# Edge-attribute segment sums spread over the four PE column groups and folded together in the stacking matmul

A Trainium2 kernel in raw Bass, reviewed for correctness before it was run.

## The reference

~~~python
import numpy as np
import jax
import jax.numpy as jnp
def _softmax(x, axis=-1):
    return jax.nn.softmax(x, axis=axis)
def _gelu(x):
    return jax.nn.gelu(x, approximate=True)
def _silu(x):
    return jax.nn.silu(x)
def _sigmoid(x):
    return jax.nn.sigmoid(x)
def _layernorm(x, axis=-1, eps=1e-05):
    m = jnp.mean(x, axis=axis, keepdims=True)
    v = jnp.var(x, axis=axis, keepdims=True)
    return (x - m) / jnp.sqrt(v + eps)
def _scatter_add(tgt, idx, src, axis=0):
    return tgt.at[idx].add(src)
def _segment_sum(src, seg, n):
    return jax.ops.segment_sum(src, seg, n)
kernel_name = 'mk_gnn_preln_d1_gnn_r32_9c816e'
def setup_inputs(seed: int=0):
    np.random.seed(seed)
    _w = jnp.asarray
    def _rec_inputs():
        import jax
        import jax.numpy as jnp
        _gk = jax.random.key(seed)
        x = -0.0003713 + 1 * jax.random.normal(jax.random.fold_in(_gk, 1), (3125, 128), jnp.float32)
        _s = jax.random.randint(jax.random.fold_in(_gk, 2), (50000,), 0, 3125, jnp.int32)
        _d = jax.random.randint(jax.random.fold_in(_gk, 3), (50000,), 0, 3125, jnp.int32)
        _loop = jnp.arange(3125, dtype=jnp.int32)
        src = jnp.concatenate([_s, _d, _loop])
        dst = jnp.concatenate([_d, _s, _loop])
        _o = jnp.argsort(dst, stable=True)
        src = src[_o]
        dst = dst[_o]
        edge_attr_16 = jax.random.uniform(jax.random.fold_in(_gk, 11), (103125, 16), jnp.float32, 0.0, 1)
        return (x, src, dst, edge_attr_16)
    x, src, dst, edge_attr_16 = _rec_inputs()
    def _L0_gnn_setup():
        import jax, jax.numpy as jnp
        import numpy as np
        N_NODES = 3125
        N_EDGES = 50000
        EMB = 128
        EDGE_F = 16
        BN_EPS = 1e-05
        def _gin_conv(x, src, dst, edge_attr, w1, b1, bn_w, bn_b, w2, b2, ew, eb):
            edge_emb = edge_attr @ ew.T + eb
            n = x.shape[0]
            agg_x = jax.ops.segment_sum(x[src], dst, num_segments=n) + x
            agg_e = jax.ops.segment_sum(edge_emb, dst, num_segments=n) + eb
            h = jnp.concatenate([agg_x, agg_e], axis=1)
            h = h @ w1.T + b1
            mean = jnp.mean(h, axis=0)
            var = jnp.mean((h - mean) ** 2, axis=0)
            h = (h - mean) * jax.lax.rsqrt(var + BN_EPS) * bn_w + bn_b
            h = jax.nn.relu(h)
            return h @ w2.T + b2
        key = jax.random.key(seed)
        ks = jax.random.split(key, 12)
        s = 0.05
        x = jax.random.normal(ks[0], (N_NODES, EMB), jnp.float32)
        edge_attr = jax.random.uniform(ks[1], (N_EDGES, EDGE_F), jnp.float32)
        edge_index = jax.random.randint(ks[2], (2, N_EDGES), 0, N_NODES, jnp.int32)
        W1 = jax.random.normal(ks[3], (5, 2 * EMB, 2 * EMB), jnp.float32) * s
        B1 = jax.random.normal(ks[4], (5, 2 * EMB), jnp.float32) * s
        BNW = jax.random.uniform(ks[5], (5, 2 * EMB), jnp.float32, 0.5, 1.5)
        BNB = jax.random.normal(ks[6], (5, 2 * EMB), jnp.float32) * s
        W2 = jax.random.normal(ks[7], (5, EMB, 2 * EMB), jnp.float32) * s
        B2 = jax.random.normal(ks[8], (5, EMB), jnp.float32) * s
        EW = jax.random.normal(ks[9], (5, EMB, EDGE_F), jnp.float32) * s
        EB = jax.random.normal(ks[10], (5, EMB), jnp.float32) * s
        return {'x': x, 'edge_attr': edge_attr, 'W1': W1, 'B1': B1, 'BNW': BNW, 'BNB': BNB, 'W2': W2, 'B2': B2, 'EW': EW, 'EB': EB, 'edge_index': edge_index}
    _L0_gnn_all = _L0_gnn_setup()
    _L0_gnn_in = {k: v for k, v in _L0_gnn_all.items() if k in ('W1', 'B1', 'BNW', 'BNB', 'W2', 'B2', 'EW', 'EB')}
    del _L0_gnn_all
    return {'x': x, 'src': src, 'dst': dst, 'edge_attr_16': edge_attr_16, 'L0_gnn_W1': _L0_gnn_in['W1'], 'L0_gnn_B1': _L0_gnn_in['B1'], 'L0_gnn_BNW': _L0_gnn_in['BNW'], 'L0_gnn_BNB': _L0_gnn_in['BNB'], 'L0_gnn_W2': _L0_gnn_in['W2'], 'L0_gnn_B2': _L0_gnn_in['B2'], 'L0_gnn_EW': _L0_gnn_in['EW'], 'L0_gnn_EB': _L0_gnn_in['EB']}
def reference(x, src, dst, edge_attr_16, L0_gnn_W1, L0_gnn_B1, L0_gnn_BNW, L0_gnn_BNB, L0_gnn_W2, L0_gnn_B2, L0_gnn_EW, L0_gnn_EB):
    import jax
    import jax.numpy as jnp
    def _L0_gnn_ref(x, edge_attr, W1, B1, BNW, BNB, W2, B2, EW, EB, edge_index):
        import jax, jax.numpy as jnp
        import numpy as np
        N_NODES = 3125
        N_EDGES = 50000
        EMB = 128
        EDGE_F = 16
        BN_EPS = 1e-05
        def _gin_conv(x, src, dst, edge_attr, w1, b1, bn_w, bn_b, w2, b2, ew, eb):
            edge_emb = edge_attr @ ew.T + eb
            n = x.shape[0]
            agg_x = jax.ops.segment_sum(x[src], dst, num_segments=n) + x
            agg_e = jax.ops.segment_sum(edge_emb, dst, num_segments=n) + eb
            h = jnp.concatenate([agg_x, agg_e], axis=1)
            h = h @ w1.T + b1
            mean = jnp.mean(h, axis=0)
            var = jnp.mean((h - mean) ** 2, axis=0)
            h = (h - mean) * jax.lax.rsqrt(var + BN_EPS) * bn_w + bn_b
            h = jax.nn.relu(h)
            return h @ w2.T + b2
        src, dst = (edge_index[0], edge_index[1])
        h = x
        for l in range(5):
            h = _gin_conv(h, src, dst, edge_attr, W1[l], B1[l], BNW[l], BNB[l], W2[l], B2[l], EW[l], EB[l])
            if l < 4:
                h = jax.nn.relu(h)
        return h
    edge_index = jnp.stack([src, dst])
    h = jnp.maximum(_layernorm(x, axis=-1), 0.0)
    x = x + _L0_gnn_ref(h, edge_attr_16, L0_gnn_W1, L0_gnn_B1, L0_gnn_BNW, L0_gnn_BNB, L0_gnn_W2, L0_gnn_B2, L0_gnn_EW, L0_gnn_EB, edge_index)
    return x
_drawn_inputs = setup_inputs
def setup_inputs(seed=0):
    import zlib
    import numpy as np
    out = dict(_drawn_inputs(seed))
    spreads = {}
    factors = {}
    for name, (base, spread) in spreads.items():
        noise = np.random.default_rng([zlib.crc32(name.encode()), seed]).standard_normal(out[name].shape)
        drawn = base * np.exp(spread * noise) if base else spread * noise
        out[name] = jnp.asarray(drawn.astype(out[name].dtype))
    for name, factor in factors.items():
        out[name] = (out[name] * factor).astype(out[name].dtype)
    return out
~~~

## The kernel before

This version passed the check below.

Parts that the change does not touch are left out, as marked.

~~~python
import concourse.bass as bass
from concourse import mybir
from contextlib import ExitStack
P = 128
N_NODES, D = 3125, 128
N_EDGES, EDGE_F = 103125, 16
HID = 2 * D
LAYERS = 5
EPS = 1e-5
NODE_TILES = -(-N_NODES // P)
LAST_ROWS = N_NODES - (NODE_TILES - 1) * P
REC = 1 + EDGE_F
GW = 3
SG = 6
SC = SG * GW
COLS = 25 * 7 * SC
STRIPS = COLS // SC
GROUPS = COLS // GW
CHUNKS = 7
CW = COLS // CHUNKS
CSTRIPS = CW // SC
WIN_G = P
WIN = 2 * P
STEP = 8
AW = NODE_TILES * GW
AP = AW + 1
SLOTS = 2
DST_SLOTS = 2
CNT_BANKS = 3
FIRSTS = -(-N_EDGES // WIN) - 1
LIN = (FIRSTS + 1) * WIN
PAIRS = LIN + WIN
FAR = 1 << 20
STRIPS0, GB = 10, 126
BLOCK0 = STRIPS0 * SG
BLOCKS = 1 + -(-(GROUPS - BLOCK0) // GB)
KEYG = BLOCK0 + (BLOCKS - 1) * GB
CHUNK_GROUPS = GROUPS // CHUNKS
OV = 2
KEYS = KEYG + OV * CHUNKS
ROW_TILES = 33
RUN = 11
TILES = ROW_TILES * NODE_TILES
STEPS = -(-(-(-N_EDGES // P)) // RUN)
DW = 40
LEAD = 6
ATTR_PARTS = ((0, 2), (2, 4), (4, 9), (9, 16), (16, 25))
DST_ROWS = (13, 12)
ORDER = -(-N_EDGES // P)
SELF_TILE = TILES
BATCH = 5
PAD_TILES = TILES + NODE_TILES
BATCHES = PAD_TILES // BATCH
UNITS = -(-NODE_TILES // 4)
UW = 4 * P
TERMS = 6
SK = TERMS * REC
PIECES = 2
UPPER = 64
LW = 504
WIDTHS = [min(LW, N_NODES - c * LW) for c in range(CHUNKS)]
WARM_START, WARM_TAIL, WARM_FLAG, WARM_NORM = 45, 4, 4, 15
LN_SCALE = 1024.0
TOP = 2.0 ** 14
ALU = mybir.AluOpType
ACT = mybir.ActivationFunctionType
F32, BF16, FP16, I32 = mybir.dt.float32, mybir.dt.bfloat16, mybir.dt.float16, mybir.dt.int32
AX = mybir.AxisListType
W1A, W2T, B1, BNW, BNB, B2 = 0, 256, 512, 514, 516, 518
WP_COLS = 646
W1B, EWB = 0, 256
MP_COLS = 256 + SK
PLUS1, S_A, S_B, M_A, M_B, EPSC, ZERO, STACK = 0, 1, 2, 3, 4, 5, 6, 8
C_COLS = STACK + SK
ds = bass.ds
STAGE, DST_AT, TAB_AT, X_AT, ATTR_AT = 616, 1640, 1706, 1772, 2028
SUMS_AT, SQUARES_AT, SHIFT_AT, NORM_AT = 7, 20, 34, 36
PICK_AT, OV_KEYS_AT, CHECK_AT = 32, 45, 74
PAIR = 2
OV_AT = (56, 60, 74, 98, 124, 148, 170)
SPARE_ROWS, LO_AT = 6, 2250
AGG0_AT, AGG0_SPAN = 68, 106
class Steps:
    def __init__(self, engine, sem, base=0):
        self.engine, self.sem, self.base, self.n = engine, sem, base, 0
    def then(self, ins):
        self.n += 1
        ins.then_inc(self.sem, 1)
        self.engine.wait_ge(self.sem, self.base + self.n)
# ... lines 90 to 123 left out
def gin_program(nc, x, first, dst_lin, pair_lin, order, dst_win, src, dst, attr, consts, wpack, mpack, out, rest_dram, starts, picks):
    assert COLS % CHUNKS == 0 and CW % SC == 0 and CHUNKS % 2 == 1 and UNITS % 2 == 1
    assert SG * AW <= 512 and PAD_TILES % BATCH == 0 and TILES * P >= N_EDGES and STEPS * RUN <= TILES
    with ExitStack() as whole:
        def sem(name):
            return whole.enter_context(nc.semaphore(name))
        def sb(ctx, name, shape, dt):
            return ctx.enter_context(nc.sbuf_tensor(name, shape, dt))
        banks = [whole.enter_context(nc.psum_tensor(f"bank{i}", [P, 512], F32)) for i in range(8)]
# ... lines 133 to 171 left out
        with ExitStack() as ctx:
# ... lines 173 to 185 left out
            ones = sb(ctx, "ones", [P, 1], F32)
            mt0 = sb(ctx, "edge_weights_f0", [SK, HID], F32)
            top = sb(ctx, "largest_excess", [CHUNKS, 8], F32)
            picked = sb(ctx, "picked", [CHUNKS, 5, OV], I32)
            pick_f = sb(ctx, "picked_start_and_first", [CHUNKS, 2, OV], F32)
            ov_col = sb(ctx, "picked_columns", [1, CHUNKS * OV], I32)
            pick_j, pick_col, pick_i = picked[:, 0, :], picked[:, 1, :], picked[:, 2, :]
            h1_words = h1[:, 0, :].bitcast(BF16)
            def carver():
                cut = [0]
                def carve(n, dt=BF16):
                    a = cut[0]
                    cut[0] += n if dt == BF16 else 2 * n
                    assert cut[0] <= 2 * (COLS - MP_COLS)
                    v = h1_words[:, a:cut[0]]
                    return v if dt == BF16 else v.bitcast(dt)
                return carve
            carve = carver()
            lo_oh = [carve(PAIR * SG * P), h1[:, 1, LO_AT:LO_AT + PAIR * SG * P // 2].bitcast(BF16)]
            a_oh = [carve(PAIR * SG * AP) for _ in range(SLOTS)]
            key_lo = carve(KEYS * 2).rearrange("p (g t) -> p g t", t=2)
            sums = agg0[0:REC, 0:CW]
            at = CW
            dst_oh = agg0[:, at:at + DST_SLOTS * RUN * DW].rearrange("p (b x) -> p b x", b=DST_SLOTS)
            at += DST_SLOTS * RUN * DW
            piece = agg0[0:SK, at:at + CW // 2].bitcast(BF16)
            at += CW // 2
            iota_d = agg0[:, at:at + DW]
            assert at + DW <= 4 * CW and LO_AT >= 5 * CW
            at = LO_AT + PAIR * SG * P // 2
            ov_st = agg0[:, at:at + OV * AW // 2].bitcast(BF16)
            assert at + OV * AW // 2 <= COLS
            words = adj_t[:, :].bitcast(I32).rearrange("p (k w) -> p k w", k=NODE_TILES)
            wordsf = adj_t[:, :].bitcast(F32).rearrange("p (k w) -> p k w", k=NODE_TILES)
            n_ov, n_gr, o0 = OV * WIN_G, CHUNK_GROUPS, ATTR_AT // 2
            def spare(k, a, n, view=wordsf):
                return view[0:CHUNKS, k, o0 + a:o0 + a + n]
# ... lines 223 to 227 left out
            ov_a = adj[0:CHUNKS, SPARE_ROWS - 1, ATTR_AT + n_ov:ATTR_AT + 2 * n_ov]
            assert OV == 2 and 3 * n_gr <= ROW_TILES * REC and 2 * n_ov <= ROW_TILES * REC
            s0 = STAGE // 2
            def pair_st(b):
# ... lines 232 to 312 left out
            s_ov = sem("overflow_added")
            cnt_ps, att_ps, stack_ps, agg0_ps = banks[0:CNT_BANKS], banks[3:5], banks[5], banks[6:8]
            def out_view(u):
                return adj[:, :, ds(u * SC, SC)].rearrange("p k (g m) -> p k g m", g=SG)
            def bank_view(b):
                return cnt_ps[b][:, 0:SG * AW].rearrange("p (g k m) -> p k g m", g=SG, m=GW)
            def equal(out, values, key, n, j):
                pairs = values[:, 0:n].rearrange("p (c t) -> p c t", t=2)
                return nc.vector.tensor_tensor(out.rearrange("p (j c t) -> p j c t", j=j, t=2),
                                               pairs.unsqueeze(1).to_broadcast([P, j, n // 2, 2]),
                                               key.unsqueeze(2).to_broadcast([P, j, n // 2, 2]), ALU.is_equal)
            def agg0_products(k, c, bank, stop):
                for s in pieces_of(k):
                    last = nc.tensor.matmul(bank[:, 0:CW], hp[:, k, s, :], adj[:, k, ds(c * CW, CW)],
                                            start=(k == 0 and s == 0), stop=stop and s == pieces_of(k)[-1])
                return last
            def stack(w):
                return nc.tensor.matmul(stack_ps[0:SK, 0:w], cst[0:REC, STACK:STACK + SK], sums[:, 0:w],
                                        start=True, stop=True, skip_group_check=True)
            def take_off(diag, w):
                return nc.tensor.matmul(stack_ps[0:SK, 0:w], diag[:, :], piece[:, 0:w], start=False, stop=True,
                                        skip_group_check=True)
            def stacked_out(out, w):
                return nc.scalar.activation(out, stack_ps[0:SK, 0:w], ACT.Identity, bias=cst[0:SK, PLUS1:PLUS1 + 1])
            with nc.Block() as block:
                @block.sync
                def _(sp):
                    sp.dma_start(first_i, first.partition_broadcast(P)).then_inc(s_first, 16)
                    at = 0
                    for h in range(2):
                        n = DST_ROWS[h] * ROW_TILES
                        sp.dma_start(dst_st(h), dst_win[:, at:at + n]).then_inc(s_dst, 16)
                        at += n
                    def attr_rows(m):
                        a, b = ATTR_PARTS[m]
                        sp.dma_start(attr_i[:, a:b, :],
                                     attr[:, a * ROW_TILES * REC:b * ROW_TILES * REC].rearrange(
                                         "p (k x) -> p k x", k=b - a)).then_inc(s_attr[m], 16)
                    attr_rows(0)
                    sp.dma_start(cst[:, :], consts).then_inc(l_c, 16)
                    sp.wait_ge(s_row[0], 16)
                    attr_rows(1)
# ... lines 355 to 390 left out
                def _(pool):
# ... lines 392 to 430 left out
                    def add_overflow(c):
# ... lines 432 to 436 left out
                        for i, col in enumerate(cols):
                            nc.gpsimd.tensor_tensor(adj[:, :, ds(col, GW)], adj[:, :, ds(col, GW)],
                                                    ov_st[:, i * AW:(i + 1) * AW].rearrange("p (k m) -> p k m", m=GW),
                                                    ALU.add).then_inc(s_ov, 1)
                    nc.gpsimd.iota(tab.rearrange("p k (r q) -> p k r q", r=3), [[P, NODE_TILES], [43, 3], [4, RUN]],
                                   base=-17, channel_multiplier=0,
# ... lines 443 to 465 left out
                def _(dve):
                    V = nc.vector
# ... lines 468 to 482 left out
                    def block_starts(b):
# ... lines 484 to 487 left out
                        V.scalar_tensor_tensor(start_i[0:n, b:b + 1], count1[0:n, b:b + 1], float(WIN),
                                               count2[0:n, b:b + 1], ALU.mult, ALU.add).then_inc(s_start, 1)
                    def make_keys(pair, hi, rel, lo, a, firsts):
                        V.tensor_scalar(hi, pair[:, :, 0], 7, 3, ALU.logical_shift_right, ALU.logical_shift_left)
                        for cut, first_dst in firsts:
                            last = V.tensor_scalar(rel[:, cut], pair[:, cut, 1], first_dst, -1.0, ALU.subtract, ALU.max)
                        steps.then(last)
                        V.scalar_tensor_tensor(lo, hi, -float(P // STEP), pair[:, :, 0], ALU.mult, ALU.add).then_inc(s_key, 1)
                        V.scalar_tensor_tensor(a, rel, float(GW), hi, ALU.min, ALU.add).then_inc(s_key, 1)
                    def keys(b):
                        dve.wait_ge(s_pair[b], 16)
                        make_keys(pair_st(b).rearrange("p (e c) -> p e c", c=2), hi_st(b), rel_st(b), lo_st(b), a_st(b),
                                  [(slice(0, WIN_G), thr[0:in_block(b), b:b + 1])])
                    def pick_overfull():
# ... lines 502 to 518 left out
                        V.tensor_scalar(pick_col, pick_j, float(GW), thr[0:CHUNKS, BLOCKS:BLOCKS + 1], ALU.mult,
                                        ALU.add).then_inc(s_pick, 1)
                    def overflow_keys():
                        for i in range(OV):
# ... lines 523 to 558 left out
                    for u in range(STRIPS):
# ... lines 560 to 604 left out
                        if u == CHECK_AT + 3:
                            steps.then(V.tensor_scalar(bad[:, 1:2], off[:, :], float(DW), None, ALU.is_ge))
                            steps.then(V.tensor_reduce(off[:, :], at_least[:, :], AX.X, ALU.min))
                            steps.then(V.tensor_scalar(bad[:, 0:1], off[:, :], 0.0, None, ALU.is_lt))
                            V.tensor_reduce(bad[:, 4:5], bad[:, 0:4], AX.X, ALU.add).then_inc(s_bad, 1)
                        if u == CHECK_AT + 8:
                            dve.wait_ge(s_all, 1)
                            V.tensor_scalar(flag[:, :], stack_ps[0:1, 0:1], 0.5, None, ALU.is_ge).then_inc(s_flag, 1)
                    dve.wait_ge(l_wp, 16)
                    w1 = wp[:, W1A:W1A + HID]
# ... lines 615 to 618 left out
                def _(pe):
# ... lines 620 to 635 left out
                    def counts(n, batch, first, tiles, own=None):
# ... lines 637 to 641 left out
                        for g in range(tiles):
                            last = nc.tensor.matmul(cnt_ps[n % CNT_BANKS][:, g * AW:(g + 1) * AW], lo[:, g * P:(g + 1) * P],
                                                    a[:, g * AP:g * AP + AW], start=(g == 0), stop=True,
                                                    skip_group_check=True)
                        if own is not None:
                            to = cnt_ps[n % CNT_BANKS][:, 0:SG * AW].rearrange("p (g k m) -> p g k m", g=SG, m=GW)
                            for k in range(own * SC // P, min((own * SC + SC - 1) // P, NODE_TILES - 1) + 1):
                                at = SC + own * SC - k * P
                                last = nc.tensor.matmul(to[:, :, k, :], ident, ident_pad[:, at:at + SC], start=False, stop=True,
                                                        skip_group_check=True)
                        last.then_inc(s_cnt, 1)
                    def attr_step(i):
                        pe.wait_ge(s_doh, i + 1)
                        k = i // 3
                        for m, (a, _) in enumerate(ATTR_PARTS):
                            if i == 3 * a:
                                pe.wait_ge(s_attr[m], 16)
                        for q in range(RUN):
                            t = (i % 3) * RUN + q
                            c0 = window_of(i, q)
                            for c in range(CHUNKS):
                                a, b = max(c0, c * CW), min(c0 + DW, (c + 1) * CW)
                                if a >= b:
                                    continue
                                opens = c not in begun
                                if opens:
                                    begun.add(c)
                                    if c >= 2:
                                        pe.wait_ge(s_sums, c - 1)
                                last = nc.tensor.matmul(att_ps[c % 2][0:REC, a - c * CW:b - c * CW],
                                                        attr_i[:, k, t * REC:(t + 1) * REC],
                                                        dst_oh[:, i % DST_SLOTS, q * DW + a - c0:q * DW + b - c0],
                                                        start=opens, stop=True, skip_group_check=True)
                        last.then_inc(s_step, 1)
                        for c in range(CHUNKS):
                            if i == last_step(c):
                                pe.sem_inc(s_att, 1)
                    begun = set()
                    pe.wait_ge(s_ident, 1)
                    pe.wait_ge(s_iota, 1)
                    for n in range(WARM_START):
                        nc.tensor.matmul(agg0_ps[1][:, 0:P], iota_lo[:, :], iota_lo[:, :], start=True, stop=True)
                    for i in range(LEAD):
                        attr_step(i)
                    transposes(0)
                    for u in range(STRIPS):
# ... lines 688 to 698 left out
                        for c in range(CHUNKS):
                            if u == step_strip(last_step(c)) + 2:
                                pe.wait_ge(s_sums, c + 1)
                                if c >= 1:
                                    pe.wait_ge(s_s6, c)
                                stack(CW).then_inc(s_stk, 1)
                            if u == step_strip(last_step(c)) + 4:
                                pe.wait_ge(s_diag_m, 1)
# ... lines 707 to 711 left out
                        if u == CHECK_AT + 6:
                            pe.wait_ge(s_bad, 1)
                            pe.wait_ge(s_s6, CHUNKS)
                            nc.tensor.matmul(stack_ps[0:1, 0:1], bad[:, 4:5], ones[:, :], start=True, stop=True,
                                             skip_group_check=True).then_inc(s_all, 1)
                        for c, k in agg0_steps(u):
                            if k == 0:
# ... lines 719 to 729 left out
                    pe.wait_ge(s_flag, 1)
                    edge_weight_product(pe, stack_ps).then_inc(m_ps, 1)
                    pe.wait_ge(s_ov, OV * CHUNKS)
                    pe.wait_ge(s_agg0_ev, c - 1)
# ... lines 734 to 741 left out
                def _(act):
                    def keys_out(b):
                        act.wait_ge(s_tr, b + 1)
                        for n, out in enumerate((key_lo, key_a)):
                            if b < BLOCKS:
                                src_ps = agg0_ps[b % 2][:, n * GB:n * GB + in_block(b)]
                                nc.scalar.activation(out[:, base_of(b):base_of(b) + in_block(b)],
                                                     src_ps.unsqueeze(2).to_broadcast([P, in_block(b), 2]),
                                                     ACT.Copy).then_inc(s_kout, 1)
                            else:
                                src_ps = agg0_ps[b % 2][:, n * GB:n * GB + OV * CHUNKS].rearrange("p (i c) -> p c i", i=OV)
                                nc.scalar.activation(out[:, KEYG:KEYG + OV * CHUNKS].rearrange("p (c i) t -> p c i t", i=OV),
                                                     src_ps.unsqueeze(3).to_broadcast([P, CHUNKS, OV, 2]),
                                                     ACT.Copy).then_inc(s_kout, 1)
                    def normalise(k):
                        nc.scalar.activation(x_st[:, k, :], x_st[:, k, :], ACT.Relu, bias=ln_shift[:, k:k + 1],
                                             scale=ln_rstd[:, k:k + 1]).then_inc(s_y, 1)
                    def high_piece(i):
                        act.wait_ge(s_y, min(4 * i + 4, NODE_TILES))
                        nc.scalar.activation(units(hp, i)[:, :, 0, :], units(x_st, i), ACT.Copy).then_inc(s_hi, 1)
                    def chunk_out(c):
                        act.wait_ge(s_agg0, c + 1)
                        if c == 5:
                            act.wait_ge(s_cnt, strip_at(STRIPS - 1) + 1)
                        nc.scalar.activation(agg0[:, c * CW:(c + 1) * CW], agg0_ps[c % 2][:, 0:CW],
                                             ACT.Copy).then_inc(s_agg0_ev, 1)
                    keys_out(0)
                    for u in range(STRIPS):
                        for c in range(CHUNKS):
                            if u == OV_AT[c]:
# ... lines 772 to 775 left out
                                nc.scalar.activation(ov_st, cnt_ps[n % CNT_BANKS][:, 0:OV * AW],
                                                     ACT.Copy).then_inc(s_ev, 1)
                        n = strip_at(u)
                        act.wait_ge(s_cnt, n + 1)
                        nc.scalar.activation(out_view(u), bank_view(n % CNT_BANKS), ACT.Copy).then_inc(s_ev, 1)
                        for b in range(1, BLOCKS):
                            if u == keys_strip(b) + 1:
                                keys_out(b)
                        if u == OV_KEYS_AT + 1:
                            keys_out(BLOCKS)
                        for c in range(CHUNKS):
                            at = u - step_strip(last_step(c))
                            if at == 1:
                                act.wait_ge(s_att, c + 1)
                                if c >= 1:
                                    act.wait_ge(s_stk, 3 * c - 2)
                                nc.scalar.activation(sums, att_ps[c % 2][0:REC, 0:CW], ACT.Copy).then_inc(s_sums, 1)
                            if at == 3:
                                if c == 0:
                                    act.wait_ge(l_c, 16)
                                act.wait_ge(s_stk, 3 * c + 1)
                                stacked_out(piece, CW).then_inc(s_pc, 1)
                            if at == 5:
                                act.wait_ge(s_stk, 3 * c + 2)
                                stacked_out(piece, CW).then_inc(s_pc, 1)
                            if at == 7:
                                act.wait_ge(s_stk, 3 * c + 3)
                                stacked_out(s6[:, c * CW:(c + 1) * CW], CW).then_inc(s_s6, 1)
                        for k in ln_tiles(u, SUMS_AT):
                            if k == 0:
                                act.wait_ge(s_x, 32)
                            nc.scalar.activation(x_st[:, k, :], x_st[:, k, :], ACT.Copy, accum_out=ln_sum[:, k:k + 1]
                                                 ).then_inc(s_sum, 1)
                            if k == NODE_TILES - 1:
                                act.wait_ge(s_sum, NODE_TILES)
                                nc.scalar.activation(ln_minus, ln_sum, ACT.Copy, scale=-1.0 / D).then_inc(s_minus, 1)
                        for k in ln_tiles(u, SQUARES_AT):
                            if k == 0:
# ... lines 814 to 866 left out
            GCHAIN = 3
            with nc.If(general > 0):
                with nc.Block() as block:
                    @block.sync
                    def _(sp):
                        def load(t):
                            sp.dma_start(g_src, src[:, ds(t * BATCH, BATCH)]).then_inc(s_gw, 16)
                            sp.dma_start(g_d, dst[:, ds(t * BATCH, BATCH)]).then_inc(s_gw, 16)
                            sp.dma_start(g_attr, attr[:, ds(t * (BATCH * REC), BATCH * REC)]).then_inc(s_gw, 16)
                        with sp.Fori(0, STRIPS) as u:
                            load(0)
# ... lines 878 to 883 left out
                        sp.wait_ge(s_gst, 16 * STRIPS)
                        sp.wait_ge(s_gev, STRIPS)
                        last_rest = rest_dram[:, (NODE_TILES - 1) * COLS:NODE_TILES * COLS]
                        sp.dma_start(last_rest[UPPER:UPPER + LAST_ROWS, :], last_rest[0:LAST_ROWS, :]).then_inc(s_gcopy, 16)
# ... lines 888 to 903 left out
                    def _(dve):
                        V = nc.vector
                        dve.wait_ge(s_gset, 1)
                        with dve.Fori(0, STRIPS) as u:
                            with dve.Fori(0, BATCHES) as t:
# ... lines 909 to 928 left out
                                dve.wait_ge(s_gcnt, u * BATCHES + t + 1)
                            V.tensor_scalar(g_first, g_first, float(SC), None, ALU.add).then_inc(s_gnext, 1)
                            dve.wait_ge(s_gev, u + 1)
                            for g in range(SG):
                                last = V.tensor_tensor(
# ... lines 934 to 939 left out
                    def _(pe):
                        def batch(u, t):
                            pe.wait_ge(s_goh, u * BATCHES + t + 1)
                            for g in range(SG):
                                for j in range(BATCH):
                                    n = g * BATCH + j
                                    nc.tensor.matmul(cnt_ps[0][:, g * AW:(g + 1) * AW], g_lo[:, j * P:(j + 1) * P],
                                                     g_a[:, n * AP:n * AP + AW], start=False, stop=True,
                                                     skip_group_check=True)
                            for j in range(BATCH):
                                last = nc.tensor.matmul(att_ps[0][0:REC, 0:SC], g_attr[:, j * REC:(j + 1) * REC],
                                                        g_dst[:, j * SC:(j + 1) * SC], start=False, stop=True,
                                                        skip_group_check=True)
                            last.then_inc(s_gcnt, 1)
                        pe.wait_ge(s_gset, 1)
                        with pe.Fori(0, STRIPS) as u:
                            nc.tensor.matmul(cnt_ps[0][:, 0:SG * AW], g_zero[:, 0:P], g_zero[:, 0:SG * AW], start=True, stop=True,
                                             skip_group_check=True)
                            nc.tensor.matmul(att_ps[0][:, 0:SC], g_zero[:, 0:P], g_zero[:, 0:SC], start=True, stop=True,
                                             skip_group_check=True)
                            with pe.Fori(0, BATCHES) as t:
                                batch(u, t)
                            pe.wait_ge(s_gev, u + 1)
                            stack(SC).then_inc(s_gstack, 1)
                            pe.wait_ge(s_gpc, 2 * u + 1)
                            take_off(diag_a, SC).then_inc(s_gstack, 1)
                            pe.wait_ge(s_gpc, 2 * u + 2)
                            take_off(diag_b, SC).then_inc(s_gstack, 1)
                            pe.wait_ge(s_grest, u + 1)
                            pe.wait_ge(s_gs6, u + 1)
                        pe.wait_ge(s_gcopy, 32)
                        pe.sem_inc(s_gfree, 1)
                        with pe.Fori(0, CHUNKS) as c:
                            nc.tensor.matmul(agg0_ps[0][:, 0:CW], g_zero[:, 0:P], g_zero[:, 0:CW], start=True, stop=True,
                                             skip_group_check=True)
                            def both(k, moving):
                                for s in pieces_of(0):
                                    last = nc.tensor.matmul(agg0_ps[0][:, 0:CW], hp[:, ds(k, 1), s, :].rearrange("p a f -> p (a f)"), moving,
                                                            start=False, stop=True, skip_group_check=True)
                                return last
                            def single(moving):
                                return nc.tensor.matmul(agg0_ps[0][:, 0:CW], hp[:, NODE_TILES - 1, 0, :], moving,
                                                        start=False, stop=True, skip_group_check=True)
                            with pe.Fori(0, NODE_TILES - 1) as k:
                                both(k, adj[:, ds(k, 1), ds(c * CW, CW)].rearrange("p a c -> p (a c)"))
                                pe.wait_ge(s_gload, (c * NODE_TILES + k + 1) * 16)
                                both(k, rest_view(0, CW)).then_inc(s_gfree, 1)
                            single(adj[:, NODE_TILES - 1, ds(c * CW, CW)])
                            pe.wait_ge(s_gload, (c + 1) * (NODE_TILES * 16))
                            single(rest_view(0, CW)).then_inc(s_gfree, 1)
                            pe.wait_ge(s_gfree, (c + 1) * NODE_TILES + 1)
                            nc.tensor.sem_inc(s_gagg, 1)
                            pe.wait_ge(s_gagg_ev, c + 1)
                    @block.scalar
                    def _(act):
                        with act.Fori(0, STRIPS) as u:
                            act.wait_ge(s_gcnt, (u + 1) * BATCHES)
                            nc.scalar.activation(out_view(u), bank_view(0), ACT.Copy)
                            nc.scalar.activation(sums[:, 0:SC], att_ps[0][0:REC, 0:SC], ACT.Copy).then_inc(s_gev, 1)
                            act.wait_ge(s_gstack, 3 * u + 1)
                            stacked_out(piece[:, 0:SC], SC).then_inc(s_gpc, 1)
                            act.wait_ge(s_gstack, 3 * u + 2)
                            stacked_out(piece[:, 0:SC], SC).then_inc(s_gpc, 1)
                            act.wait_ge(s_gstack, 3 * u + 3)
                            stacked_out(s6[:, ds(u * SC, SC)], SC).then_inc(s_gs6, 1)
                        with act.Fori(0, CHUNKS) as c:
                            act.wait_ge(s_gagg, c + 1)
                            nc.scalar.activation(agg0[:, ds(c * CW, CW)], agg0_ps[0][:, 0:CW], ACT.Copy).then_inc(s_gagg_ev, 1)
        with ExitStack() as ctx:
            aggT = sb(ctx, "aggT", [P, LW], F32)
            uw = sb(ctx, "bound_parts", [P, HID], F32)
            mt = uw[0:SK, :]
            row = sb(ctx, "bound_row", [P, 4, D], F32)
            ones = sb(ctx, "ones2", [P, P], F32)
# ... lines 1014 to 1047 left out
            BN_STEPS = 4
            WSTEPS, M_STEPS = 16, 4
# ... lines 1050 to 1068 left out
            with nc.Block() as block:
# ... lines 1070 to 1196 left out
                def _(act):
                    def evac_agg(l, c, b, final):
# ... lines 1199 to 1202 left out
                        if c == CHUNKS - 1 and not final:
                            act.wait_ge(w2_scaled, l + 1)
                        nc.scalar.activation(sums_of(c), agg_ps[b][:, 0:WIDTHS[c]], ACT.Copy).then_inc(agg_ev, 1)
                    def evac_h1(l, c, b):
                        for h in range(2):
# ... lines 1208 to 1219 left out
                    def normalise(l, final):
                        act.wait_ge(mv_done, l + 1)
                        nc.scalar.activation(sd[:, :], mv[:, :, 1], ACT.Sqrt, bias=cst[:, EPSC:EPSC + 1]).then_inc(sd_done, 1)
                        act.wait_ge(bn_ready, l + 1)
                        for u in range(UNITS + 2):
# ... lines 1225 to 1247 left out
                def _(dve):
                    V = nc.vector
# ... lines 1250 to 1287 left out
                    def scale_back(l, steps):
                        steps.then(V.tensor_scalar(row[:, 3, :], row[:, 2, :], 1.0 / TOP, None, ALU.mult))
                        steps.then(V.tensor_tensor(row[:, 1, :], row[:, 3, :], ident[:, :], ALU.mult))
                        V.tensor_reduce(inv[:, 0:1], row[:, 1, :], AX.X, ALU.add).then_inc(w2_scaled, 1)
                    def statistics(l, c, b, last=False):
                        cols = WIDTHS[c]
                        for h in range(2):
                            dve.wait_ge(w1_done, (l * CHUNKS + c) * 2 + h + 1)
                            V.bn_stats(stats[:, h, ds(c * 6, 6)], w1_ps[b][h][:, 0:cols]
                                       ).then_inc(st_last if last and h == 1 else st_done, 1)
                    def bn(l):
                        statistics(l, CHUNKS - 1, 0, True)
# ... lines 1300 to 1317 left out
                    def add_bias(l, u):
                        k, r = tiles_of(u), rows_of(u)
                        dve.wait_ge(w2_done, l * UNITS + u + 1)
                        V.tensor_tensor(unit_view(0, u), w2_view(u),
                                        wp[0:r, B2:B2 + D].unsqueeze(1).to_broadcast([r, k, D]), ALU.add).then_inc(t_done, 1)
                    def low_piece(l, u):
                        dve.wait_ge(hi_done, l * UNITS + u + 1)
# ... lines 1325 to 1327 left out
                    def residual(l, u):
                        k, r = tiles_of(u), rows_of(u)
                        dve.wait_ge(t_done, l * UNITS + u + 1)
                        V.tensor_tensor(unit_view(1, u), unit_view(0, u), x_res[0:r, 4 * u:4 * u + k, :],
                                        ALU.add).then_inc(o_done, 1)
                    def layer(l, final):
                        steps = weights(l, final)
# ... lines 1335 to 1352 left out
def kernel(x, src, dst, edge_attr_16, L0_gnn_W1, L0_gnn_B1, L0_gnn_BNW, L0_gnn_BNB, L0_gnn_W2, L0_gnn_B2,
# ... lines 1354 to 1378 left out
    first = np.ascontiguousarray(dst_lin[WIN::WIN].reshape(1, FIRSTS))
    w1, w2 = np.asarray(L0_gnn_W1), np.asarray(L0_gnn_W2)
    ew, eb = np.asarray(L0_gnn_EW), np.asarray(L0_gnn_EB)
    wpack = np.zeros((LAYERS, P, WP_COLS), np.float32)
    wpack[:, :, W1A:W1A + HID] = w1[:, :, :D].transpose(0, 2, 1)
    wpack[:, :, W2T:W2T + HID] = w2.transpose(0, 2, 1).reshape(LAYERS, 2, P, D).transpose(0, 2, 1, 3).reshape(LAYERS, P, HID)
    for at, v in ((B1, L0_gnn_B1), (BNW, L0_gnn_BNW), (BNB, L0_gnn_BNB)):
        wpack[:, :, at:at + 2] = np.asarray(v).reshape(LAYERS, 2, P).transpose(0, 2, 1)
    wpack[:, :, B2:B2 + D] = np.asarray(L0_gnn_B2)[:, None, :]
    mpack = np.zeros((LAYERS, P, MP_COLS), np.float32)
    mpack[:, :, W1B:W1B + HID] = w1[:, :, D:].transpose(0, 2, 1)
    for t in range(TERMS):
        mpack[:, :, EWB + t * REC] = eb
        mpack[:, :, EWB + t * REC + 1:EWB + (t + 1) * REC] = ew
    consts = np.zeros((P, C_COLS), np.float32)
    for t, (s_piece, m_piece) in enumerate(((0, 0), (0, 1), (0, 2), (1, 0), (1, 1), (2, 0))):
        rows = slice(t * REC, (t + 1) * REC)
        consts[t * REC, PLUS1] = 1.0
        consts[rows, S_A] = -1.0 if s_piece >= 1 else 0.0
        consts[rows, S_B] = -1.0 if s_piece >= 2 else 0.0
        consts[rows, M_A] = -1.0 if m_piece >= 1 else 0.0
        consts[rows, M_B] = -1.0 if m_piece >= 2 else 0.0
        consts[0:REC, STACK + t * REC:STACK + (t + 1) * REC] = np.eye(REC)
    consts[:, EPSC] = EPS
    arrays = {
        "x": np.ascontiguousarray(x), "first": first, "dst_lin": dst_lin, "pair": pair, "order": order,
        "dst_win": dst_win,
        "src": by_tile(src, 0, np.arange(N_NODES)),
        "dst": by_tile(dst, -1, np.arange(N_NODES)), "attr": attr, "consts": consts, "wpack": wpack, "mpack": mpack,
    }
    nc = bacc.Bacc("TRN2", target_bir_lowering=False, num_devices=1)
    ins = [nc.dram_tensor(n, a.shape, mybir.dt.from_np(a.dtype), kind="ExternalInput").ap() for n, a in arrays.items()]
    out = nc.dram_tensor("out", (N_NODES, D), F32, kind="ExternalOutput").ap()
    def scratch(name, shape, dt):
        return nc.dram_tensor(name, shape, dt, kind="Internal").ap()
    gin_program(nc, *ins, out, scratch("rest_dram", (P, NODE_TILES * COLS), BF16),
                scratch("starts", (KEYG,), I32), scratch("picks", (OV * CHUNKS,), I32))
    r = run_bass_kernel_spmd(nc, [arrays], core_ids=[0])
    return r.results[0]["out"]
~~~

## The change

The edge-attribute sums use only 17 output columns of the PE array, so consecutive edge tiles are dealt round-robin to four 32-column groups, each accumulating in its own PSUM quadrant of the chunk's bank. One ScalarE copy then evacuates the whole bank. The stacking matmul contracts over all 128 partitions with the identity repeated at partitions 0, 32, 64 and 96, so the four partial sums are added at no extra cost. The general fallback path keeps the single-group form through `stack_general`.

~~~diff
--- before.py
+++ after.py
@@ -70,8 +70,10 @@
 WP_COLS = 646
 W1B, EWB = 0, 256
 MP_COLS = 256 + SK
 PLUS1, S_A, S_B, M_A, M_B, EPSC, ZERO, STACK = 0, 1, 2, 3, 4, 5, 6, 8
+GROUP_COLS = 32
+COL_GROUPS = P // GROUP_COLS
 C_COLS = STACK + SK
 ds = bass.ds
 STAGE, DST_AT, TAB_AT, X_AT, ATTR_AT = 616, 1640, 1706, 1772, 2028
 SUMS_AT, SQUARES_AT, SHIFT_AT, NORM_AT = 7, 20, 34, 36
@@ -203,9 +205,9 @@
             carve = carver()
             lo_oh = [carve(PAIR * SG * P), h1[:, 1, LO_AT:LO_AT + PAIR * SG * P // 2].bitcast(BF16)]
             a_oh = [carve(PAIR * SG * AP) for _ in range(SLOTS)]
             key_lo = carve(KEYS * 2).rearrange("p (g t) -> p g t", t=2)
-            sums = agg0[0:REC, 0:CW]
+            sums = agg0[:, 0:CW]
             at = CW
             dst_oh = agg0[:, at:at + DST_SLOTS * RUN * DW].rearrange("p (b x) -> p b x", b=DST_SLOTS)
             at += DST_SLOTS * RUN * DW
             piece = agg0[0:SK, at:at + CW // 2].bitcast(BF16)
@@ -326,9 +328,12 @@
                     last = nc.tensor.matmul(bank[:, 0:CW], hp[:, k, s, :], adj[:, k, ds(c * CW, CW)],
                                             start=(k == 0 and s == 0), stop=stop and s == pieces_of(k)[-1])
                 return last
             def stack(w):
-                return nc.tensor.matmul(stack_ps[0:SK, 0:w], cst[0:REC, STACK:STACK + SK], sums[:, 0:w],
+                return nc.tensor.matmul(stack_ps[0:SK, 0:w], cst[:, STACK:STACK + SK], sums[:, 0:w],
+                                        start=True, stop=True, skip_group_check=True)
+            def stack_general(w):
+                return nc.tensor.matmul(stack_ps[0:SK, 0:w], cst[0:REC, STACK:STACK + SK], sums[0:REC, 0:w],
                                         start=True, stop=True, skip_group_check=True)
             def take_off(diag, w):
                 return nc.tensor.matmul(stack_ps[0:SK, 0:w], diag[:, :], piece[:, 0:w], start=False, stop=True,
                                         skip_group_check=True)
@@ -662,14 +667,15 @@
                             for c in range(CHUNKS):
                                 a, b = max(c0, c * CW), min(c0 + DW, (c + 1) * CW)
                                 if a >= b:
                                     continue
-                                opens = c not in begun
+                                g = (i * RUN + q) % COL_GROUPS
+                                opens = (c, g) not in begun
                                 if opens:
-                                    begun.add(c)
-                                    if c >= 2:
+                                    if c >= 2 and not any((c, other) in begun for other in range(COL_GROUPS)):
                                         pe.wait_ge(s_sums, c - 1)
-                                last = nc.tensor.matmul(att_ps[c % 2][0:REC, a - c * CW:b - c * CW],
+                                    begun.add((c, g))
+                                last = nc.tensor.matmul(att_ps[c % 2][g * GROUP_COLS:g * GROUP_COLS + REC, a - c * CW:b - c * CW],
                                                         attr_i[:, k, t * REC:(t + 1) * REC],
                                                         dst_oh[:, i % DST_SLOTS, q * DW + a - c0:q * DW + b - c0],
                                                         start=opens, stop=True, skip_group_check=True)
                         last.then_inc(s_step, 1)
@@ -788,9 +794,9 @@
                             if at == 1:
                                 act.wait_ge(s_att, c + 1)
                                 if c >= 1:
                                     act.wait_ge(s_stk, 3 * c - 2)
-                                nc.scalar.activation(sums, att_ps[c % 2][0:REC, 0:CW], ACT.Copy).then_inc(s_sums, 1)
+                                nc.scalar.activation(sums, att_ps[c % 2][:, 0:CW], ACT.Copy).then_inc(s_sums, 1)
                             if at == 3:
                                 if c == 0:
                                     act.wait_ge(l_c, 16)
                                 act.wait_ge(s_stk, 3 * c + 1)
@@ -959,9 +965,9 @@
                                              skip_group_check=True)
                             with pe.Fori(0, BATCHES) as t:
                                 batch(u, t)
                             pe.wait_ge(s_gev, u + 1)
-                            stack(SC).then_inc(s_gstack, 1)
+                            stack_general(SC).then_inc(s_gstack, 1)
                             pe.wait_ge(s_gpc, 2 * u + 1)
                             take_off(diag_a, SC).then_inc(s_gstack, 1)
                             pe.wait_ge(s_gpc, 2 * u + 2)
                             take_off(diag_b, SC).then_inc(s_gstack, 1)
@@ -994,9 +1000,9 @@
                     def _(act):
                         with act.Fori(0, STRIPS) as u:
                             act.wait_ge(s_gcnt, (u + 1) * BATCHES)
                             nc.scalar.activation(out_view(u), bank_view(0), ACT.Copy)
-                            nc.scalar.activation(sums[:, 0:SC], att_ps[0][0:REC, 0:SC], ACT.Copy).then_inc(s_gev, 1)
+                            nc.scalar.activation(sums[0:REC, 0:SC], att_ps[0][0:REC, 0:SC], ACT.Copy).then_inc(s_gev, 1)
                             act.wait_ge(s_gstack, 3 * u + 1)
                             stacked_out(piece[:, 0:SC], SC).then_inc(s_gpc, 1)
                             act.wait_ge(s_gstack, 3 * u + 2)
                             stacked_out(piece[:, 0:SC], SC).then_inc(s_gpc, 1)
@@ -1397,9 +1403,10 @@
         consts[rows, S_A] = -1.0 if s_piece >= 1 else 0.0
         consts[rows, S_B] = -1.0 if s_piece >= 2 else 0.0
         consts[rows, M_A] = -1.0 if m_piece >= 1 else 0.0
         consts[rows, M_B] = -1.0 if m_piece >= 2 else 0.0
-        consts[0:REC, STACK + t * REC:STACK + (t + 1) * REC] = np.eye(REC)
+        for g in range(COL_GROUPS):
+            consts[g * GROUP_COLS:g * GROUP_COLS + REC, STACK + t * REC:STACK + (t + 1) * REC] = np.eye(REC)
     consts[:, EPSC] = EPS
     arrays = {
         "x": np.ascontiguousarray(x), "first": first, "dst_lin": dst_lin, "pair": pair, "order": order,
         "dst_win": dst_win,
~~~

## The check

The check is the build for the chip, then a run in the instruction-level simulator with its race detector on. The run must end, and the outputs must be finite and agree with the reference within bounds. The ways it can end:

A. it passes
B. a data race: two accesses to the same memory (SBUF, PSUM or DRAM) that nothing orders, a PSUM bank conflict among them
C. a semaphore race: a wait that different increments can meet, or an increment or clear that is not ordered with a wait and can change what the wait sees
D. deadlock or hang: instructions wait on each other for ever, whether the build finds the cycle, the simulator stops, or the run times out
E. NaN or inf turns up in an output or on the way
F. wrong values: finite, but they differ from the reference by more than the check allows
G. a read of memory that was never written or still holds another tile's data, or an access out of bounds
H. the build refuses the kernel: no space, an operand or instruction that the hardware rules do not allow, or a check of the builder such as low-precision accumulation
I. the chip stops the program with an error

## The review, before the run

**Least trusted place: the partitions of `att_ps` between the groups.**
- Each attribute matmul writes `att_ps[c % 2][g * GROUP_COLS:g * GROUP_COLS + REC, ...]` with REC = 17. The written partitions are 0–16, 32–48, 64–80 and 96–112.
- The evacuation is now `nc.scalar.activation(sums, att_ps[c % 2][:, 0:CW], ACT.Copy)`, which reads all 128. Partitions 17–31, 49–63, 81–95 and 113–127, 60 in all, are read without any visible write.
- `att_ps` is `banks[3:5]`. The warm-up matmuls write `agg0_ps[1]` (bank 7), the counts write banks 0–2, and stacking writes bank 5. The key transposes that `keys_out` reads are in `agg0_ps`.
- The only visible full-height write of an `att_ps` bank is the `g_zero` matmul. It covers `att_ps[0]` only, in the general block, after this path.
- The diff adds no memset, and the earlier version read only `[0:REC]`, so it needed none.
- The Trainium skill's PSUM page says `first_mm` clears bits and not data, and that inactive partitions of a written quadrant keep their old data. `start=opens` therefore does not zero the gap.

**Consequence.** Unwritten PSUM is NaN in the simulator, so `sums` receives NaN in 60 partitions at chunk 0. `stack` contracts `cst[:, STACK:STACK + SK]` with those rows. The zero weights there do not help, because 0 × NaN is NaN. All of `stack_ps[0:102, 0:450]` would become NaN, then `piece`, `s6` and the output. The first bad instruction is the chunk 0 copy.

**Column coverage inside each quadrant: safe.** The `tab` iota (base -17, steps 128, 43 and 4) suggests window starts of 128k + 43r + 4q − 17. Tiles advance by at most 4 columns, so one group advances by at most 16 against DW = 40, leaving no gap. At chunk 0 the first four windows start below 0 and are clipped to column 0. At step 73 the last tile of each group starts at 3126 or later, so it reaches column 3150.

**Accumulation flags: safe.** `opens` is tracked per `(c, g)`. A start clears one bank × quadrant, and the groups sit in different quadrants. Neighbouring chunks use different banks.

**Bank reuse: safe.** The first group to open chunk c ≥ 2 waits `s_sums >= c - 1`, which is the copy of chunk c−2. The `any(...)` test runs before `begun.add`, and later groups follow on the same PE queue.

**Semaphores: unchanged counts.** `s_step` still rises once per step, `s_att` once per chunk, and `s_sums` once per copy. Each copy for c ≥ 1 still waits `s_stk >= 3c − 2`, so the previous `stack` has finished reading `sums`.

**Wider `sums`.** It now claims `agg0[:, 0:CW]` on all partitions. `dst_oh`, `piece` and `iota_d` start at column CW or later. `chunk_out(0)` rewrites the same columns after the last stack, in the same engine order as before. A hidden user of partitions 17–127 is possible but none is visible.

**Constants: safe.** The identity copies occupy rows 0–16, 32–48, 64–80 and 96–112 of columns STACK onward. PLUS1 and the S/M columns are separate, and the remaining STACK rows are finite zeros.

**General path: safe.** `stack_general` and `sums[0:REC, 0:SC]` reproduce the old operands.

**Build rules.** Output starts 0, 32, 64 and 96 are legal column tiles, and 17 columns fit in a 32-column tile. K = 128, and 450 fp32 columns fit one bank. A small doubt remains over fp32 matmuls at column tile 96.

**Numerics.** Without the gap, four fp32 partial sums added with unit weights would agree with the old result up to rounding.

The failure is a read of unwritten PSUM, which this simulator shows as NaN on the way to the output. That makes E the likely report, with G close behind.

Chances: A 9%, B 4%, C 1%, D 1%, E 47%, F 3%, G 29%, H 5%, I 1%.

Forecast: E

## The result

The version read memory that it had not written, or went out of bounds.

~~~text
RuntimeError: Attempt to read data for psum tensor bank3 (id: 4) accessed memory that's partially uninitialized
~~~

## The repair

A later version passed the same check. Against the failing version:

~~~diff
--- before.py
+++ after.py
@@ -663,27 +663,28 @@
                                 pe.wait_ge(s_attr[m], 16)
                         for q in range(RUN):
                             t = (i % 3) * RUN + q
                             c0 = window_of(i, q)
                             for c in range(CHUNKS):
                                 a, b = max(c0, c * CW), min(c0 + DW, (c + 1) * CW)
                                 if a >= b:
                                     continue
                                 g = (i * RUN + q) % COL_GROUPS
-                                opens = (c, g) not in begun
-                                if opens:
-                                    if c >= 2 and not any((c, other) in begun for other in range(COL_GROUPS)):
+                                if c not in begun:
+                                    begun.add(c)
+                                    if c >= 2:
                                         pe.wait_ge(s_sums, c - 1)
-                                    begun.add((c, g))
+                                    nc.tensor.matmul(att_ps[c % 2][:, 0:CW], ident, ident_pad[:, 0:1].to_broadcast([P, CW]),
+                                                     start=True, stop=True, skip_group_check=True)
                                 last = nc.tensor.matmul(att_ps[c % 2][g * GROUP_COLS:g * GROUP_COLS + REC, a - c * CW:b - c * CW],
                                                         attr_i[:, k, t * REC:(t + 1) * REC],
                                                         dst_oh[:, i % DST_SLOTS, q * DW + a - c0:q * DW + b - c0],
-                                                        start=opens, stop=True, skip_group_check=True)
+                                                        start=False, stop=True, skip_group_check=True)
                         last.then_inc(s_step, 1)
                         for c in range(CHUNKS):
                             if i == last_step(c):
                                 pe.sem_inc(s_att, 1)
                     begun = set()
                     pe.wait_ge(s_ident, 1)
                     pe.wait_ge(s_iota, 1)
                     for n in range(WARM_START):
                         nc.tensor.matmul(agg0_ps[1][:, 0:P], iota_lo[:, :], iota_lo[:, :], start=True, stop=True)
~~~

## Why

**The fault.** The change made the evacuation of the attribute sums read the whole height of the bank: `nc.scalar.activation(sums, att_ps[c % 2][:, 0:CW], ACT.Copy)`. The matmuls that fill the bank do not write that height. Each writes `att_ps[c % 2][g * GROUP_COLS:g * GROUP_COLS + REC, a - c * CW:b - c * CW]`.

With REC = 1 + 16 = 17 and GROUP_COLS = 32, the four groups cover partitions 0–16, 32–48, 64–80 and 96–112, which is 68 partitions. The other 60 (17–31, 49–63, 81–95, 113–127) have no visible writer before that copy. The version before read only `att_ps[c % 2][0:REC, 0:CW]`, exactly the written rows.

**How the message arises.** `att_ps` is `banks[3:5]`, so `bank3` is `att_ps[0]`, the bank of even chunks. ScalarE takes the chunks in order, and its copy for chunk 0 is the first visible read of that bank. It waits for `s_att` to reach 1, an increment that the PE makes after issuing the chunk's last products, but the 60 rows are still unwritten. The simulator reports a read that is "partially uninitialized", which fits 68 of 128 rows.

`start=opens` could not help. By the Trainium skill's PSUM page, a start clears written-bits and not data. Partitions of a quadrant that the output does not name keep whatever they held. The zero rows that `consts` has in the gaps come too late, because they act in `stack`, after the copy.

**The repair.** The cure is the opening matmul, the first to touch a chunk:
- `nc.tensor.matmul(att_ps[c % 2][:, 0:CW], ident, ident_pad[:, 0:1].to_broadcast([P, CW]),` with `start=True` writes all 128 partitions and all 450 columns.
- The use `ident_pad[:, at:at + SC]` with `at = SC + own * SC - k * P` implies that the identity begins at column SC = 18, so column 0 lies in the padding. It is then zero, and the product writes zeros. The definition of `ident_pad` is not printed; the passing check agrees with this reading.
- The group matmuls become `start=False` and add onto those zeros.

The bookkeeping follows from this. There is now one opener per chunk, so `begun` holds chunks again. `pe.wait_ge(s_sums, c - 1)` stands before the opener, which overwrites all four quadrants of a bank that the copy of chunk c−2 reads. The failing version already waited before the first group's product, so the ordering there was not the fault.

This cures the read and does not merely silence the check. Every byte copied has a defined value, and the gap rows carry zeros into zero weights. The wider `sums`, the repeated identity in `consts` and `stack_general` stayed as they were, so they were not at fault.

**What is not settled.** The message names the bank, not the instruction or the rows. That it was chunk 0's copy is read from the code. The opener would also fill any column that a group left unwritten within its 17 rows, so the pass alone does not separate the two. The review's count of window starts argues against such a gap, but `window_of` is not printed. Whether the group matmuls could have kept their own starts after the zeroing is not run.

## On a chip

A chip would not refuse this read: by the Trainium skill's PSUM page, unwritten PSUM reads 0.0 in the first kernel of a fresh process and otherwise keeps what earlier kernels left. The code multiplies those 60 rows by zeros in `cst[:, STACK:STACK + SK]`, so finite leftovers add nothing. A leftover NaN or infinity would be expected to spoil the sums through 0 × NaN or 0 × infinity, which no run shows.

## The review in hindsight

The review named the cause: the 60 partitions between the groups, the missing full-height write, and "The first bad instruction is the chunk 0 copy." It chose another letter, E, and gave G 29%.

The step that went wrong is the second half of "Unwritten PSUM is NaN in the simulator, so `sums` receives NaN in 60 partitions at chunk 0." It assumed that the copy would complete and hand NaN on to `stack`. The simulator stopped at the read itself.

The order of events favoured G. The copy from `att_ps[0]` comes before `stack`, `piece`, `s6` and any output, and a read of never-written memory is what G describes. The review's own closing line calls the failure "a read of unwritten PSUM". A NaN report needed one further step, that the read be let through, and nothing in the code showed that it would be.

Its other checks (column coverage, bank reuse, semaphore counts, the constants) are consistent with the repair, which left those parts alone or kept their ordering.

## What to carry to other kernels

When a copy out of PSUM is widened to the full height of a bank, list the partitions that every matmul into that bank writes and compare the two sets. Outputs narrower than 32 rows placed in separate quadrants leave gaps, and a start flag clears written-bits there, not data. Zero weights downstream do not make the read legal, since the copy happens first. A full-size zero product that opens the bank, followed by accumulating products, gives every byte that it covers a value; check that it covers all that the copy reads and that it waits for the bank's previous reader.
